# Moving the second pair's transposition, the scale preparation, most FFN weight preparation and the low-part flag into the slots and bursts of the first attention step

A Trainium2 kernel in raw Bass, reviewed for correctness before it was run.

## The reference

~~~python
import numpy as np
import jax
import jax.numpy as jnp
def _softmax(x, axis=-1):
    return jax.nn.softmax(x, axis=axis)
def _gelu(x):
    return jax.nn.gelu(x, approximate=True)
def _silu(x):
    return jax.nn.silu(x)
def _sigmoid(x):
    return jax.nn.sigmoid(x)
def _layernorm(x, axis=-1, eps=1e-05):
    m = jnp.mean(x, axis=axis, keepdims=True)
    v = jnp.var(x, axis=axis, keepdims=True)
    return (x - m) / jnp.sqrt(v + eps)
def _scatter_add(tgt, idx, src, axis=0):
    return tgt.at[idx].add(src)
def _segment_sum(src, seg, n):
    return jax.ops.segment_sum(src, seg, n)
kernel_name = 'mk_seq_postln_d1_jaxref_r8_c81600'
def setup_inputs(seed: int=0):
    np.random.seed(seed)
    _w = jnp.asarray
    def _L0_attn_setup():
        import jax, jax.numpy as jnp
        import numpy as np
        B, N = (2, 256)
        H, R = (8, 64)
        IN_DIM, OUT_DIM = (64, 64)
        D = IN_DIM + OUT_DIM
        INIT = 1.0
        key = jax.random.key(seed)
        k1, k2, k3, k4 = jax.random.split(key, 4)
        x = jax.random.normal(k1, (B, N, D), dtype=jnp.float32)
        Wq = jax.random.normal(k2, (H * R, D), dtype=jnp.float32) * (INIT / np.sqrt(H * R * D))
        Wk = jax.random.normal(k3, (H * R, D), dtype=jnp.float32) * (INIT / np.sqrt(H * R * D))
        Wv = jax.random.normal(k4, (H * D, D), dtype=jnp.float32) * (INIT / np.sqrt(H * D * D))
        Wk = Wk.at[:, -1].set(0.0)
        rows = np.arange(1, H + 1) * D - 1
        Wv = Wv.at[rows, :IN_DIM].set(0.0)
        return {'x': x, 'Wq': Wq, 'Wk': Wk, 'Wv': Wv}
    _L0_attn_in = _L0_attn_setup()
    def _L0_ffn_setup():
        import jax, jax.numpy as jnp
        import numpy as np
        D_IN, D_HID = (128, 512)
        def _ternary(key, shape):
            return jax.random.randint(key, shape, -1, 2).astype(jnp.float32)
        def _tlin(x, w, s):
            return jnp.einsum('bsi,oi->bso', x, w) * s
        key = jax.random.key(seed)
        ks = jax.random.split(key, 12)
        inv = lambda fan: 1.0 / np.sqrt(fan).astype(np.float32)
        return {'x': jax.random.normal(ks[0], (4, 256, D_IN), dtype=jnp.float32), 'w1_w': _ternary(ks[1], (D_HID, D_IN)), 'w1_s': jax.random.uniform(ks[2], (D_HID,), dtype=jnp.float32) * inv(D_IN), 'w2_w': _ternary(ks[3], (D_HID, D_IN)), 'w2_s': jax.random.uniform(ks[4], (D_HID,), dtype=jnp.float32) * inv(D_IN), 'h1_w': _ternary(ks[5], (D_HID, D_HID)), 'h1_s': jax.random.uniform(ks[6], (D_HID,), dtype=jnp.float32) * inv(D_HID), 'h2_w': _ternary(ks[7], (D_HID, D_HID)), 'h2_s': jax.random.uniform(ks[8], (D_HID,), dtype=jnp.float32) * inv(D_HID), 'w3_w': _ternary(ks[9], (D_IN, D_HID)), 'w3_s': jax.random.uniform(ks[10], (D_IN,), dtype=jnp.float32) * inv(D_HID)}
    _L0_ffn_in = _L0_ffn_setup()
    _d = {'L0_attn_x': _L0_attn_in['x'], 'L0_attn_Wq': _L0_attn_in['Wq'], 'L0_attn_Wk': _L0_attn_in['Wk'], 'L0_attn_Wv': _L0_attn_in['Wv'], 'L0_ffn_w1_w': _L0_ffn_in['w1_w'], 'L0_ffn_w1_s': _L0_ffn_in['w1_s'], 'L0_ffn_w2_w': _L0_ffn_in['w2_w'], 'L0_ffn_w2_s': _L0_ffn_in['w2_s'], 'L0_ffn_h1_w': _L0_ffn_in['h1_w'], 'L0_ffn_h1_s': _L0_ffn_in['h1_s'], 'L0_ffn_h2_w': _L0_ffn_in['h2_w'], 'L0_ffn_h2_s': _L0_ffn_in['h2_s'], 'L0_ffn_w3_w': _L0_ffn_in['w3_w'], 'L0_ffn_w3_s': _L0_ffn_in['w3_s']}
    _x0 = _d['L0_attn_x']
    _d['L0_attn_x'] = jax.random.normal(jax.random.fold_in(jax.random.key(seed), 1), (32, 256, 128), dtype=_x0.dtype)
    del _x0
    return _d
def reference(L0_attn_x, L0_attn_Wq, L0_attn_Wk, L0_attn_Wv, L0_ffn_w1_w, L0_ffn_w1_s, L0_ffn_w2_w, L0_ffn_w2_s, L0_ffn_h1_w, L0_ffn_h1_s, L0_ffn_h2_w, L0_ffn_h2_s, L0_ffn_w3_w, L0_ffn_w3_s):
    def _L0_attn_ref(x, Wq, Wk, Wv):
        import jax, jax.numpy as jnp
        import numpy as np
        B, N = (2, 256)
        H, R = (8, 64)
        IN_DIM, OUT_DIM = (64, 64)
        D = IN_DIM + OUT_DIM
        INIT = 1.0
        b, n, d = x.shape
        Q = (x @ Wq.T).reshape(b, n, H, R)
        K = (x @ Wk.T).reshape(b, n, H, R)
        V = (x @ Wv.T).reshape(b, n, H, d)
        attn = jnp.einsum('bnhr,bmhr->bhnm', Q, K)
        attn = jax.nn.softmax(attn, axis=-1)
        out = jnp.einsum('bhnm,bmhd->bnd', attn, V)
        return out
    def _L0_ffn_ref(x, w1_w, w1_s, w2_w, w2_s, h1_w, h1_s, h2_w, h2_s, w3_w, w3_s):
        import jax, jax.numpy as jnp
        import numpy as np
        D_IN, D_HID = (128, 512)
        def _ternary(key, shape):
            return jax.random.randint(key, shape, -1, 2).astype(jnp.float32)
        def _tlin(x, w, s):
            return jnp.einsum('bsi,oi->bso', x, w) * s
        h = jax.nn.silu(_tlin(x, w1_w, w1_s)) * _tlin(x, w2_w, w2_s)
        h = jax.nn.gelu(_tlin(h, h1_w, h1_s), approximate=False)
        h = jax.nn.gelu(_tlin(h, h2_w, h2_s), approximate=False)
        return _tlin(h, w3_w, w3_s)
    x = L0_attn_x
    x = _layernorm(x + _L0_attn_ref(x, L0_attn_Wq, L0_attn_Wk, L0_attn_Wv), axis=-1)
    x = _layernorm(x + _L0_ffn_ref(x, L0_ffn_w1_w, L0_ffn_w1_s, L0_ffn_w2_w, L0_ffn_w2_s, L0_ffn_h1_w, L0_ffn_h1_s, L0_ffn_h2_w, L0_ffn_h2_s, L0_ffn_w3_w, L0_ffn_w3_s), axis=-1)
    return x
_drawn_inputs = setup_inputs
def setup_inputs(seed=0):
    import zlib
    import numpy as np
    out = dict(_drawn_inputs(seed))
    spreads = {}
    factors = {'L0_attn_Wq': 8.0,
     'L0_attn_Wk': 8.0,
     'L0_attn_Wv': 8.0,
     'L0_ffn_w1_w': 8.0,
     'L0_ffn_w1_s': 8.0,
     'L0_ffn_w2_w': 8.0,
     'L0_ffn_w2_s': 8.0,
     'L0_ffn_h1_w': 8.0,
     'L0_ffn_h1_s': 8.0,
     'L0_ffn_h2_w': 8.0,
     'L0_ffn_h2_s': 8.0,
     'L0_ffn_w3_w': 8.0,
     'L0_ffn_w3_s': 8.0}
    for name, (base, spread) in spreads.items():
        noise = np.random.default_rng([zlib.crc32(name.encode()), seed]).standard_normal(out[name].shape)
        drawn = base * np.exp(spread * noise) if base else spread * noise
        out[name] = jnp.asarray(drawn.astype(out[name].dtype))
    for name, factor in factors.items():
        out[name] = (out[name] * factor).astype(out[name].dtype)
    return out
~~~

## The kernel before

This version passed the check below.

Parts that the change does not touch are left out, as marked.

~~~python
from contextlib import ExitStack
import concourse.bass as bass
from concourse import mybir
F32 = mybir.dt.float32
F32R = mybir.dt.float32r
I32 = mybir.dt.int32
ACT = mybir.ActivationFunctionType
ALU = mybir.AluOpType
AX = mybir.AxisListType
P = 128
D = 128
HID = 512
KC = HID // P
EPS = 1e-5
LEAD = 3
LAG = 2
RING = 4
AT1_SLOT = 2
NORM1_SLOT = 3
X1T_SLOT = 4
L1_SLOTS = (5, 6, 7, 8)
L2_SLOT = 9
# ... lines 23 to 25 left out
XT_SLOT = 14
L4_SLOT = 14
YT_SLOT = 15
NORM2_SLOT = 9
TILES_BEFORE = ((0, 1, 2), (3,), (4, 5), (6, 7))
# ... lines 31 to 41 left out
def layer_kernel(nc, x, wq, wk, wv, w1_w, w1_s, w2_w, w2_s, h1_w, h1_s, h2_w, h2_s, w3_w, w3_s, out):
    B, N, _ = x.shape
    H = wv.shape[0] // D
    R = wq.shape[0] // H
    PAIRS = B // 2
    TOK = 2 * N
    TT = TOK // P
    NT = N // P
    J = 2 * H
    VT = TT * H * D // TOK
    V_ORDER = [(0, 0), (1, 0), (0, 1), (1, 1), (2, 0), (3, 0), (2, 1), (3, 1)]
    V_OF_UNIT = {0: 2, H // 2: 4, H: 6, H + H // 2: 8}
# ... lines 54 to 59 left out
    with ExitStack() as ctx:
        def sb(name, shape, dt=F32, at=None):
            return (at or ctx).enter_context(nc.sbuf_tensor(name, shape, dt))
        def sem(name):
            return ctx.enter_context(nc.semaphore(name))
        ident = sb("ident", [P, P])
        minus_half = sb("minus_half", [P, TT])
        NSC = 4 * KC + 2
# ... lines 68 to 112 left out
        bank = [ctx.enter_context(nc.psum_tensor(f"bank{n}", [P, 512], F32)) for n in range(8)]
# ... lines 114 to 118 left out
        AT_BANK = [pj, ff[0]]
        X1T_BANK, YT_BANK, L4_BANK, XT_BANK = ff[1], ff[1], ff[0], pj
        T_FIRST = [pt[0], pt[1], acc, pj, ff[0], ff[1], pt[0], pt[1]]
        V_FIRST = [acc, pj, ff[0], ff[1]]
        V_BANKS = [pj, pt[(L2_SLOT + 1) % 2]]
        T_BANKS = [pj, pt[(L3_SLOT + 1) % 2]]
        PREP_BANK = [sc[0], sc[1], ff[0], ff[1]]
        SCALES_BANK, FLAG_BANK = ff[0], ff[0]
# ... lines 127 to 132 left out
        s_t_mm, s_t_hi, s_t_lo = sem("t_mm"), sem("t_hi"), sem("t_lo")
        s_v_mm, s_v_hi, s_v_lo = sem("v_mm"), sem("v_hi"), sem("v_lo")
        s_sc, s_max, s_exp, s_inv, s_norm = (sem(n) for n in ("scores", "max", "exp", "inv", "norm"))
        s_pt_mm, s_pt_hi, s_pt_lo, s_pv = (sem(n) for n in ("pt_mm", "pt_hi", "pt_lo", "pv"))
        s_acc, s_at, s_radd = sem("acc_copied"), sem("at_mm"), sem("res_added")
# ... lines 138 to 146 left out
        block = ctx.enter_context(nc.Block())
        def steps(eng, step, between):
            step((None, 0), True, True, False, False)
            between()
            step((None, 1), True, True, True, False)
            last = (PAIRS - 3) // 2 * 2
            with eng.Fori(2, last - 1, 2) as r:
                step((r, 0), True, True, True, True)
                step((r, 1), True, True, True, True)
            for i in range(last, PAIRS + 2):
                step((None, i), i < PAIRS, i + 1 < PAIRS, i <= PAIRS, True)
        G_ATT = 4
        PREP = [(a_hi[:, 0:4, :], a_lo[:, 0:4, :]), (a_hi[:, 4:8, :], a_lo[:, 4:8, :]),
                (wv_hi[:, 0:512], wv_lo[:, 0:512]), (wv_hi[:, 512:1024], wv_lo[:, 512:1024]),
                (w1_hi[:, :], w1_lo[:, :]), (w2_hi[:, :], w2_lo[:, :])]
        PREP += [(h1_hi[:, c, :], h1_lo[:, c, :]) for c in range(KC)]
        PREP += [(h2_hi[:, c, :], h2_lo[:, c, :]) for c in range(KC)]
        PREP += [(w3_hi[:, :, :], w3_lo[:, :, :])]
        NPREP = len(PREP)
        FIRST_PREP_SLOT = 2
        def prep_of_slot(j, ffn, cur):
            g = G_ATT + j - FIRST_PREP_SLOT
            return g if cur and not ffn and G_ATT <= g < NPREP else None
        def hold(eng, s, value):
            eng.wait_ge(s, value)
            eng.sem_inc(s_held)
        def prep_bank(g, like):
            b = (PREP_BANK[g] if g < G_ATT else ff[g % 2])[:, :]
            return b.rearrange("p (c n) -> p c n", n=D) if len(like.shape) == 3 else b
        def units(i, j, cur, nxt, ahead):
            if j + ahead < J:
                return [(i, j + ahead)] if cur else []
            return [(plus(i, 1), j + ahead - J)] if nxt else []
        def fills(i, cur, nxt):
            return [(k, i, 4 + k) if k < 4 else (k, plus(i, 1), k - 4)
                    for k in range(2 * KC) if (cur if k < 4 else nxt)]
        def v_cols(n):
            t, half = V_ORDER[n]
            return t, slice(half * TOK, (half + 1) * TOK)
        def v_bank(i, n):
            return V_FIRST[n] if is_first(i) and n < len(V_FIRST) else V_BANKS[n % 2]
        def t_bank(i, h):
            return T_FIRST[h] if is_first(i) else T_BANKS[h % 2]
        def xt_of(i):
            return xt_hi[i[1] % 2], xt_lo[i[1] % 2]
        def alone(f):
            return f[0] is None and f[1] == PAIRS - 1
        def l1_banks(f, c):
            return ((ff[0], ff[1]), (sc[0], sc[1]), (pt[0], pt[1]), (pj, acc))[c] if alone(f) else (ff[0], ff[1])
        def l2_bank(f, o):
            return (ff[0], ff[1], sc[0], sc[1])[o] if alone(f) else ff[o % 2]
        def l3_bank(f, o):
            return (pt[0], pt[1], pj, acc)[o] if alone(f) else ff[o % 2]
        def act_of(f, c):
            return prob[:, c, :, :].rearrange("p t n -> p (t n)") if alone(f) else act32[:, c % 2, :]
        @block.sync
        def _(sp):
# ... lines 204 to 207 left out
            for n, s in enumerate((w1_s, w2_s, h1_s, h2_s)):
                sp.dma_start(scales_in[n * KC:(n + 1) * KC, :], s.rearrange("(c p) -> c p", p=P)).then_inc(s_wf, 16)
            for n in (4 * KC, 4 * KC + 1):
                sp.dma_start(scales_in[n:n + 1, :], w3_s.rearrange("(a p) -> a p", a=1)).then_inc(s_wf, 16)
            sp.dma_start(w1_in[:, :, :], w1_w.rearrange("(c p) d -> p c d", p=P)).then_inc(s_wf, 16)
            sp.dma_start(w2_in[:, :, :], w2_w.rearrange("(c p) d -> p c d", p=P)).then_inc(s_wf, 16)
            sp.dma_start(h1_in[:, :, :], h1_w.rearrange("(c p) d -> p c d", p=P)).then_inc(s_wf, 16)
            sp.dma_start(h2_in[:, :, :], h2_w.rearrange("(c p) d -> p c d", p=P)).then_inc(s_wf, 16)
            sp.dma_start(w3_in[:, :], w3_w).then_inc(s_wf, 16)
            sp.dma_start(res[:, :, :], x_rows[0]).then_inc(s_res, 16)
            for i in (1, 2):
                sp.wait_ge(s_xt_mm, i)
                sp.dma_start(x_in[:, :, :], x_rows[i]).then_inc(s_xin, 16)
            def step(i, cur, nxt, ffn, tail):
                if ffn and cur:
                    sp.wait_ge(s_x1, count(i, 1, 0))
# ... lines 224 to 233 left out
        def _(pool):
            nc.gpsimd.memset(ident[:, :], 0.0).then_inc(s_zero, 1)
            nc.gpsimd.memset(minus_half[:, :], -0.5).then_inc(s_zero, 1)
            pool.wait_ge(s_zero, 1)
            nc.gpsimd.affine_select(out=ident[:, :], in_=ident[:, :], compare_op=ALU.not_equal, fill=1.0,
                                    base=0, pattern=[[-1, P]], channel_multiplier=1).then_inc(s_ident, 1)
            def norm(i, j):
                pool.wait_ge(s_inv, count(i, J, j + 1))
                nc.gpsimd.tensor_tensor(prob[:, j % RING, :, :], prob[:, j % RING, :, :],
                                        inv_total[:, j % RING, :].unsqueeze(2).to_broadcast([P, NT, N]),
                                        ALU.mult).then_inc(s_norm, 1)
            def lo_part(f, c, hi, lo, s_in, s_lo):
                pool.wait_ge(s_in, count(f, KC, c + 1))
# ... lines 247 to 258 left out
            for j in range(LEAD - 1):
                norm((None, 0), j)
            def step(i, cur, nxt, ffn, tail):
                f, g = plus(i, -1), plus(i, -2)
                for j in range(J):
# ... lines 264 to 290 left out
        def _(act):
            def copy(dst, src):
                return nc.scalar.activation(dst, src, ACT.Copy)
            def prep(g):
                act.wait_ge(s_prep_mm, g + 1)
                copy(PREP[g][0], prep_bank(g, PREP[g][0])).then_inc(s_prep_hi, 1)
            def xt_part(i):
                act.wait_ge(s_xt_mm, count(i, 1, 1))
                copy(xt_of(i)[0][:, :], XT_BANK[:, :]).then_inc(s_xt_hi, 1)
            def t_part(i, h):
                act.wait_ge(s_t_mm, count(i, H, h + 1))
                copy(t_hi[:, h, :], t_bank(i, h)[:, :]).then_inc(s_t_hi, 1)
            def v_part(i, n):
                t, cols = v_cols(n)
                act.wait_ge(s_v_mm, count(i, VT, n + 1))
                copy(v_hi[:, t, cols], v_bank(i, n)[:, :]).then_inc(s_v_hi, 1)
            def acc_copy(i, b):
                act.wait_ge(s_pv, count(i, J, (b + 1) * H))
                if b == 0:
                    need(act, s_silu, count(i, KC, 0))
                else:
                    need(act, s_yt_mm, count(i, 1, 0))
                copy(at, acc[:, b * N:(b + 1) * N]).then_inc(s_acc, 1)
            def exp(i, j):
                act.wait_ge(s_max, count(i, J, j + 1))
                need(act, s_pt_mm, count(i, J, j - RING + 1))
                for nt in range(NT):
# ... lines 318 to 321 left out
            def pt_part(i, j):
                act.wait_ge(s_pt_mm, count(i, J, j + 1))
                need(act, s_pv, count(i, J, j - RING + 1))
                copy(pt_hi[:, j % RING, :, :], pt[j % 2].rearrange("p (t n) -> p t n", n=N)).then_inc(s_pt_hi, 1)
            def tanh(f, c):
                act.wait_ge(s_z1, count(f, KC, c + 1))
                if c == 0:
                    act.wait_ge(s_at, count(f, 2, 2))
                else:
                    act.wait_ge(s_silu, count(f, KC, c))
                nc.scalar.activation(tanh_out[:, :], l1_banks(f, c)[0][:, :], ACT.Tanh,
                                     scale=half_s1[:, c:c + 1]).then_inc(s_tanh, 1)
            def l1_hi(f, c):
                act.wait_ge(s_gate, count(f, KC, c + 1))
                copy(odd_hi[:, c, :], act_of(f, c)).then_inc(s_1hi, 1)
            def gelu(f, c, n_scale, bank_of, s_mm, s_prior_lo, n_prior, s_out):
                act.wait_ge(s_mm, count(f, KC, c + 1))
                if not alone(f):
                    act.wait_ge(s_prior_lo, count(f, KC, n_prior))
                nc.scalar.activation(act_of(f, c), bank_of(f, c)[:, :], ACT.Gelu,
                                     scale=scales[:, n_scale * KC + c:n_scale * KC + c + 1]).then_inc(s_out, 1)
            prep(0)
            prep(1)
            xt_part((None, 0))
            prep(2)
            prep(3)
            first = (None, 0)
            for h in range(6):
                t_part(first, h)
            exp(first, 0)
            t_part(first, 6)
            exp(first, 1)
            t_part(first, 7)
            v_part(first, 0)
            exp(first, 2)
            for n in range(1, 4):
                v_part(first, n)
            xt_part((None, 1))
            act.wait_ge(s_scales_mm, 1)
            copy(scales[:, :], SCALES_BANK[:, 0:NSC]).then_inc(s_scales, 1)
            def step(i, cur, nxt, ffn, tail):
                f, i1, i2 = plus(i, -1), plus(i, 1), plus(i, 2)
                for j in range(J):
                    g = prep_of_slot(j - 1, ffn, cur)
                    if g is not None:
                        prep(g)
                    after_burst = j - 1 in (L2_SLOT, L3_SLOT)
                    if cur and not after_burst:
                        pt_part(i, j)
                    if ffn and alone(f) and j in L1_SLOTS:
                        tanh(f, j - L1_SLOTS[0])
                    if ffn and j - 1 in L1_SLOTS:
                        l1_hi(f, j - 1 - L1_SLOTS[0])
                    if ffn and not alone(f) and j in L1_SLOTS:
                        tanh(f, j - L1_SLOTS[0])
                    if ffn and j == LAG - 1:
                        acc_copy(f, 1)
                    if ffn and j == X1T_SLOT:
                        act.wait_ge(s_x1t_mm, count(f, 1, 1))
                        copy(x1t_hi[:, :], X1T_BANK[:, :]).then_inc(s_x1t_hi, 1)
                    for pair, u in units(i, j, cur, nxt, LEAD):
                        if j not in (L2_SLOT, L3_SLOT):
                            exp(pair, u)
                    if cur and after_burst:
                        pt_part(i, j)
                    if j == L2_SLOT:
                        tiles = fills(i, cur, nxt)
                        for c in range(KC):
                            for k, pair, n in tiles:
                                if c == 0 and k == (1 if ffn else 2):
                                    for unit in units(i, j, cur, nxt, LEAD):
                                        exp(*unit)
                                    acc_copy(i, 0)
                                if k in TILES_BEFORE[c]:
                                    v_part(pair, n)
                            if ffn:
                                gelu(f, c, 2, l2_bank, s_l2, *((s_1lo, KC - 1 + c) if c < 2 else (s_2lo, c - 1)), s_gelu2)
                    if j == L3_SLOT:
                        for c in range(KC):
                            for h in TILES_BEFORE[c] if nxt else ():
                                if h == (1 if ffn else 2):
                                    exp(i, j + LEAD)
                                t_part(i1, h)
                            if cur and not nxt and c == 0:
                                exp(i, j + LEAD)
                            if ffn:
                                gelu(f, c, 3, l3_bank, s_l3, *((s_2lo, KC - 1 + c) if c < 2 else (s_3lo, c - 1)), s_gelu3)
                    if cur and exists(i2) and j == XT_SLOT:
                        xt_part(i2)
                    if ffn and j == L4_SLOT:
                        act.wait_ge(s_l4, count(f, 1, 1))
                        if cur:
                            act.wait_ge(s_at, count(i, 2, 1))
                        nc.scalar.activation(yt[:, :], L4_BANK[:, :], ACT.Copy,
                                             scale=scales[:, 4 * KC:4 * KC + 1]).then_inc(s_yt, 1)
            steps(act, step, lambda: None)
        @block.vector
        def _(dve):
            def minus(dst, src, hi):
                return nc.vector.tensor_tensor(dst, src, hi.bitcast(F32), ALU.subtract)
            def prep(g):
                hi, lo = PREP[g]
                dve.wait_ge(s_prep_hi, g + 1)
                minus(lo, prep_bank(g, lo), hi).then_inc(s_prep_lo, 1)
            def largest_lo(g):
                lo = PREP[g][1]
                dve.wait_ge(s_prep_lo, g + 1)
                nc.vector.tensor_reduce(lo_max[:, g - G_ATT:g - G_ATT + 1], lo.bitcast(F32),
                                        AX.X if len(lo.shape) == 2 else AX.XY,
                                        ALU.max, apply_absolute_value=True).then_inc(s_lomax, 1)
            def xt_part(i):
                hi, lo = xt_of(i)
                dve.wait_ge(s_xt_hi, count(i, 1, 1))
# ... lines 435 to 438 left out
            def v_part(i, n):
                t, cols = v_cols(n)
                dve.wait_ge(s_v_hi, count(i, VT, n + 1))
                minus(v_lo[:, t, cols], v_bank(i, n)[:, :], v_hi[:, t, cols]).then_inc(s_v_lo, 1)
            def row_max(i, j):
                dve.wait_ge(s_sc, count(i, J, j + 1))
                nc.vector.tensor_reduce(neg_max[:, j % RING, :], sc[j % 2].rearrange("p (t m) -> p t m", m=N),
                                        AX.X, ALU.max, negate=True).then_inc(s_max, 1)
            def inverse(i, j):
                dve.wait_ge(s_exp, count(i, J, j + 1))
                nc.vector.reciprocal(inv_total[:, j % RING, :], total[:, j % RING, :]).then_inc(s_inv, 1)
            def res_add(i, b):
                dve.wait_ge(s_at, count(i, 2, b + 1))
# ... lines 452 to 456 left out
            def stats(i, src, tiles, stat, mv, s_src, n_src, s_st, s_mv):
                dve.wait_ge(s_src, n_src)
                for t in tiles:
                    nc.vector.bn_stats(stat[:, t, :], src[:, t, :]).then_inc(s_st, 1)
                for t in tiles:
                    hold(dve, s_st, count(i, TT, t + 1))
                    nc.vector.bn_aggr(mv[:, t, :], stat[:, t, :]).then_inc(s_mv, 1)
            def stats_res(i, b):
                stats(i, res, range(NT * b, NT * (b + 1)), stats1, mv1, s_radd, count(i, 2, b + 1), s_st1, s_mv1)
# ... lines 466 to 480 left out
            def gate(f, c):
# ... lines 482 to 488 left out
                else:
                    dve.wait_ge(s_1lo, count(f, KC, c - 1))
                nc.vector.scalar_tensor_tensor(out=a32, in0=tanh_out[:, :], scalar=1.0,
                                               in1=z1[:, :], op0=ALU.add, op1=ALU.mult).then_inc(s_silu, 1)
                dve.wait_ge(s_silu, count(f, KC, c + 1))
                dve.wait_ge(s_z2, count(f, KC, c + 1))
                nc.vector.scalar_tensor_tensor(out=a32, in0=z2[:, :], scalar=half_s12[:, c:c + 1],
                                               in1=a32, op0=ALU.mult, op1=ALU.mult).then_inc(s_gate, 1)
            def hi_part(f, c, hi, lo, s_in, s_hi, s_lo):
                dve.wait_ge(s_in, count(f, KC, c + 1))
                nc.vector.tensor_copy(hi[:, c, :], act_of(f, c)).then_inc(s_hi, 1)
                if alone(f):
                    dve.wait_ge(s_hi, count(f, KC, c + 1))
                    minus(lo[:, c, :], act_of(f, c), hi[:, c, :]).then_inc(s_lo, 1)
            first = (None, 0)
            prep(0)
            prep(1)
            xt_part(first)
            prep(2)
            prep(3)
            for h in range(6):
                t_part(first, h)
            row_max(first, 0)
            row_max(first, 1)
            t_part(first, 6)
            inverse(first, 0)
            t_part(first, 7)
            row_max(first, 2)
            inverse(first, 1)
            for n in range(4):
                v_part(first, n)
            xt_part((None, 1))
            dve.wait_ge(s_scales, 1)
            nc.vector.tensor_scalar(half_s1[:, :], scales[:, 0:KC], 0.5, None, ALU.mult).then_inc(s_halves, 1)
            dve.wait_ge(s_halves, 1)
            nc.vector.tensor_tensor(half_s12[:, :], half_s1[:, :], scales[:, KC:2 * KC], ALU.mult).then_inc(s_halves, 1)
            dve.wait_ge(s_halves, 2)
            def step(i, cur, nxt, ffn, tail):
                f, g, i1, i2 = (plus(i, n) for n in (-1, -2, 1, 2))
                for j in range(J):
                    for pair, u in units(i, j, cur, nxt, LEAD):
                        row_max(pair, u)
                    for pair, u in units(i, j, cur, nxt, LEAD - 1):
                        inverse(pair, u)
                    group = prep_of_slot(j - 1, ffn, cur)
                    if group is not None:
                        prep(group)
                    if ffn and j == NORM1_SLOT:
                        norm1(f)
# ... lines 538 to 540 left out
                    if cur:
                        dve.wait_ge(s_pt_hi, count(i, J, j + 1))
                        minus(pt_lo[:, j % RING, :, :], pt[j % 2].rearrange("p (t n) -> p t n", n=N),
                              pt_hi[:, j % RING, :, :]).then_inc(s_pt_lo, 1)
                    if group is not None:
                        largest_lo(group)
                    if ffn and j == X1T_SLOT:
                        dve.wait_ge(s_x1t_hi, count(f, 1, 1))
                        minus(x1t_lo[:, :], X1T_BANK[:, :], x1t_hi[:, :]).then_inc(s_x1t_lo, 1)
                    if ffn and j in L1_SLOTS:
                        gate(f, j - L1_SLOTS[0])
                    if j == L2_SLOT:
                        tiles = fills(i, cur, nxt)
                        for c in range(KC):
                            for k, pair, n in tiles:
                                if k in TILES_BEFORE[c]:
                                    v_part(pair, n)
                                if tail and c == 0 and k == 1:
                                    stats_y(g)
                            if tail and not cur and c == 0:
                                stats_y(g)
                            if ffn:
                                hi_part(f, c, even_hi, even_lo, s_gelu2, s_2hi, s_2lo)
                    if cur and j == AT0_SLOT:
                        res_add(i, 0)
                    if j == L3_SLOT:
                        for c in range(KC):
                            for h in TILES_BEFORE[c] if nxt else ():
                                t_part(i1, h)
                            if ffn:
                                hi_part(f, c, odd_hi, odd_lo, s_gelu3, s_3hi, s_3lo)
                    if cur and exists(i2) and j == XT_SLOT:
                        xt_part(i2)
                    if cur and j == STATS1_SLOT:
                        stats_res(i, 0)
                    if ffn and j == YT_SLOT:
                        dve.wait_ge(s_yt_mm, count(f, 1, 1))
                        need(dve, s_yfree, count(f, 16, 0))
                        nc.vector.tensor_tensor(y[:, :, :], YT_BANK.rearrange("p (t d) -> p t d", d=D),
                                                x1[:, :, :], ALU.add).then_inc(s_yadd, 1)
            def flag():
                dve.wait_ge(s_lomax, NPREP - G_ATT)
                nc.vector.tensor_reduce(lo_max[:, 15:16], lo_max[:, 0:NPREP - G_ATT], AX.X, ALU.max).then_inc(s_lomax, 1)
                dve.wait_ge(s_flagt, 1)
                nc.vector.tensor_reduce(lo_flag[0:1, 0:1], FLAG_BANK[0:1, 0:P], AX.X, ALU.max).then_inc(s_flag, 1)
            steps(dve, step, flag)
        @block.tensor
        def _(pe):
            mm, turn = nc.tensor.matmul, nc.tensor.transpose
            any_lo = []
            def three(dst, w_hi, w_lo, m_hi, m_lo, start, stop):
                mm(dst, w_hi, m_hi, start=start, stop=False)
                mm(dst, w_hi, m_lo, start=False, stop=False)
                return mm(dst, w_lo, m_hi, start=False, stop=stop)
            def turns(dst, blocks, s_out):
                for n, b in enumerate(blocks):
                    last = turn(dst[:, n * P:(n + 1) * P], b, ident[:, :])
                last.then_inc(s_out, 1)
            def turn_x(i):
                pe.wait_ge(s_xin, count(i, 16, 16))
                turns(XT_BANK, [x_in[:, t, :] for t in range(TT)], s_xt_mm)
            def project_t(i, h):
                hi, lo = xt_of(i)
# ... lines 604 to 623 left out
            def turn_prob(i, j):
# ... lines 625 to 629 left out
                if j == L2_SLOT + 1:
                    pe.wait_ge(s_v_lo, count(i, VT, VT + 4 if exists(plus(i, 1)) else VT))
                if j == L3_SLOT + 1 and exists(plus(i, 1)):
                    pe.wait_ge(s_t_lo, count(plus(i, 1), H, H))
# ... lines 634 to 636 left out
            def times_v(i, j):
                b, h = j // H, j % H
                pe.wait_ge(s_pt_lo, count(i, J, j + 1))
                if j in V_OF_UNIT:
                    pe.wait_ge(s_v_lo, count(i, VT, V_OF_UNIT[j]))
                if h == 0:
                    need(pe, s_acc, count(i, 2, b))
# ... lines 644 to 680 left out
            def layer23(f, between, w_hi, w_lo, m_hi, m_lo, prior, s_parts, s_gelu, s_out, with_lo):
                for o in range(KC):
# ... lines 683 to 688 left out
                    layer(ff[o % 2][:, :], [w_hi[:, c, cols] for c in range(KC)],
                          [w_lo[:, c, cols] for c in range(KC)], [m_hi[:, c, :] for c in range(KC)],
                          [m_lo[:, c, :] for c in range(KC)], with_lo,
                          s_parts if o == 0 else None, count(f, KC, 1),
                          lambda: between(2 * o + 1)).then_inc(s_out, 1)
            def layer_wide(f, bank_of, w_hi, w_lo, m_hi, m_lo, s_parts, s_out, with_lo):
                for c in range(KC):
# ... lines 696 to 707 left out
            def layer4(f, with_lo):
                if not alone(f):
                    pe.wait_ge(s_gelu3, count(f, KC, 3))
                layer(L4_BANK[:, :], [w3_hi[:, c, :] for c in range(KC)], [w3_lo[:, c, :] for c in range(KC)],
# ... lines 712 to 714 left out
            for g in range(2):
                for h in range(4):
                    last = mm(PREP_BANK[g][:, h * D:(h + 1) * D], wq_in[:, 4 * g + h, :], wk_in[:, 4 * g + h, :],
                              start=True, stop=True)
                last.then_inc(s_prep_mm, 1)
            first = (None, 0)
            pe.wait_ge(s_ident, 1)
            turn_x(first)
            pe.wait_ge(s_wv, 16)
            for g in range(2):
                turns(PREP_BANK[2 + g], [wv_in[:, 4 * g + h, :] for h in range(4)], s_prep_mm)
            blocks = [[w1_in[:, c, :] for c in range(KC)], [w2_in[:, c, :] for c in range(KC)]]
            for w in (h1_in, h2_in):
                blocks += [[w[:, o, c * P:(c + 1) * P] for o in range(KC)] for c in range(KC)]
            blocks += [[w3_in[:, c * P:(c + 1) * P] for c in range(KC)]]
            pe.wait_ge(s_prep_lo, 2)
            pe.wait_ge(s_xt_lo, 1)
            for h in range(6):
                if h == 4:
                    pe.wait_ge(s_prep_lo, G_ATT)
                project_t(first, h)
            scores(first, 0)
            scores(first, 1)
            project_t(first, 6)
            project_t(first, 7)
            scores(first, 2)
            for n in range(4):
                pe.wait_ge(s_t_lo, 3 + n)
                project_v(first, n)
            pe.wait_ge(s_v_lo, 2)
            turn_x((None, 1))
            pe.wait_ge(s_v_lo, 3)
            pe.wait_ge(s_wf, 16 * 11)
            turn(SCALES_BANK[:, 0:NSC], scales_in[:, :], ident[0:NSC, 0:NSC]).then_inc(s_scales_mm, 1)
            def step(i, cur, nxt, ffn, tail):
                f, i1, i2 = plus(i, -1), plus(i, 1), plus(i, 2)
                for j in range(J):
                    for pair, u in units(i, j, cur, nxt, LEAD):
                        scores(pair, u)
                    if cur:
                        turn_prob(i, j)
                    if ffn and j == AT1_SLOT:
                        need(pe, s_yt, count(f, 1, 0))
                        turn_attention(f, 1)
                    if j >= LAG and cur:
                        times_v(i, j - LAG)
                    if j < LAG and ffn:
                        times_v(f, j - LAG + J)
                    g = prep_of_slot(j, ffn, cur)
                    if g is not None:
                        if g < G_ATT + 2:
                            pe.wait_ge(s_scales, 1)
                            pe.wait_ge(s_v_lo, 4)
                        else:
                            pe.wait_ge(s_prep_lo, g - 1)
                        turns(prep_bank(g, bank[0][:, :]), blocks[g - G_ATT], s_prep_mm)
                    if ffn and j == X1T_SLOT:
                        pe.wait_ge(s_x1, count(f, 1, 1))
                        need(pe, s_yadd, count(f, 1, 0))
                        turns(X1T_BANK, [x1[:, t, :] for t in range(TT)], s_x1t_mm)
                    if ffn and j in L1_SLOTS:
                        either(lambda w: layer1(f, j - L1_SLOTS[0], w))
                    if j == L2_SLOT:
                        def values(place):
                            for k, pair, n in fills(i, cur, nxt):
                                if k == place:
                                    if k == 0 and nxt:
                                        pe.wait_ge(s_xt_lo, count(i1, 1, 1))
                                    elif k == 0:
                                        pe.wait_ge(s_t_lo, count(i, H, H - 1))
                                    elif k == 1:
                                        pe.wait_ge(s_pt_lo, count(i, J, j))
                                    else:
                                        pe.wait_ge(s_v_lo, count(i, VT, k + 3))
                                    project_v(pair, n)
                        if ffn and alone(f):
                            either(lambda w: layer_wide(f, l2_bank, h1_hi, h1_lo, odd_hi, odd_lo, s_1lo, s_l2, w))
                        elif ffn:
                            either(lambda w: layer23(f, values, h1_hi, h1_lo, odd_hi, odd_lo, ((s_silu, KC), (s_gate, KC)),
                                                     s_1lo, s_gelu2, s_l2, w))
                        else:
                            for k in range(2 * KC):
                                values(k)
                    if cur and j == AT0_SLOT:
                        pe.wait_ge(s_v_lo, count(i, VT, VT + 3 if nxt else VT - 1))
                        turn_attention(i, 0)
                    if j == L3_SLOT:
                        def heads(h):
                            if nxt:
                                if h == 0:
                                    pe.wait_ge(s_radd, count(i, 2, 1))
                                elif h == 1:
                                    pe.wait_ge(s_pt_lo, count(i, J, j))
                                else:
                                    pe.wait_ge(s_t_lo, count(i1, H, h - 1))
                                project_t(i1, h)
                        if ffn and alone(f):
                            either(lambda w: layer_wide(f, l3_bank, h2_hi, h2_lo, even_hi, even_lo, s_2lo, s_l3, w))
                        elif ffn:
                            either(lambda w: layer23(f, heads, h2_hi, h2_lo, even_hi, even_lo,
                                                     ((s_gelu2, KC - 1), (s_gelu2, KC)),
                                                     s_2lo, s_gelu3, s_l3, w))
                        else:
                            for h in range(2 * KC):
                                heads(h)
                    if cur and exists(i2) and j == XT_SLOT:
                        pe.wait_ge(s_t_lo, count(i1, H, H - 1))
                        turn_x(i2)
                    if ffn and j == L4_SLOT:
                        either(lambda w: layer4(f, w))
                    if ffn and j == YT_SLOT:
                        pe.wait_ge(s_yt, count(f, 1, 1))
                        turns(YT_BANK, [yt[:, t * P:(t + 1) * P] for t in range(TT)], s_yt_mm)
            def flag():
                pe.wait_ge(s_lomax, NPREP - G_ATT + 1)
                pe.wait_ge(s_prep_lo, NPREP)
                turn(FLAG_BANK[0:1, 0:P], lo_max[:, 15:16], ident[:, :]).then_inc(s_flagt, 1)
                pe.wait_ge(s_flag, 1)
                any_lo.append(pe.value_load(lo_flag[0:1, 0:1].bitcast(I32)))
            steps(pe, step, flag)
_INS = ["L0_attn_x", "L0_attn_Wq", "L0_attn_Wk", "L0_attn_Wv", "L0_ffn_w1_w", "L0_ffn_w1_s", "L0_ffn_w2_w",
        "L0_ffn_w2_s", "L0_ffn_h1_w", "L0_ffn_h1_s", "L0_ffn_h2_w", "L0_ffn_h2_s", "L0_ffn_w3_w", "L0_ffn_w3_s"]
def kernel(**inputs):
    import numpy as np
    import concourse.bacc as bacc
    from concourse.bass_utils import run_bass_kernel_spmd
    nc = bacc.Bacc("TRN2", target_bir_lowering=False, num_devices=1)
    arrays, args = {}, []
    for name in _INS:
        a = np.ascontiguousarray(inputs[name])
        arrays[f"in_{name}"] = a
        args.append(nc.dram_tensor(f"in_{name}", a.shape, mybir.dt.from_np(a.dtype), kind="ExternalInput").ap())
    shape = arrays["in_L0_attn_x"].shape
    args.append(nc.dram_tensor("out_x", shape, F32, kind="ExternalOutput").ap())
    layer_kernel(nc, *args)
    r = run_bass_kernel_spmd(nc, [arrays], core_ids=[0])
    return r.results[0]["out_x"]
~~~

## The change

The change shortens the prologue and fills idle time in the first step, where no FFN work runs yet. The transposition of pair 1 and the scale columns moves from the prologue to slot 1. Weight groups 4 to 6 keep slots 2 to 4, and groups 7 to 14 are interleaved with the V and T projection bursts, one group after every second tile. The reduction that decides whether weight low parts matter is spread over late slots of step 0, so that only the register load stays between steps 0 and 1.

~~~diff
--- before.py
+++ after.py
@@ -162,12 +162,14 @@
         PREP += [(h1_hi[:, c, :], h1_lo[:, c, :]) for c in range(KC)]
         PREP += [(h2_hi[:, c, :], h2_lo[:, c, :]) for c in range(KC)]
         PREP += [(w3_hi[:, :, :], w3_lo[:, :, :])]
         NPREP = len(PREP)
-        FIRST_PREP_SLOT = 2
+        START_SLOT = 1
+        PREP_SLOTS = {2: G_ATT, 3: G_ATT + 1, 4: G_ATT + 2}
         def prep_of_slot(j, ffn, cur):
-            g = G_ATT + j - FIRST_PREP_SLOT
-            return g if cur and not ffn and G_ATT <= g < NPREP else None
+            return PREP_SLOTS.get(j) if cur and not ffn else None
+        def prep_of_tile(j, k, ffn):
+            return G_ATT + 3 + (j == L3_SLOT) * KC + k // 2 if not ffn and k % 2 == 1 else None
         def hold(eng, s, value):
             eng.wait_ge(s, value)
             eng.sem_inc(s_held)
         def prep_bank(g, like):
@@ -355,11 +357,8 @@
             v_part(first, 0)
             exp(first, 2)
             for n in range(1, 4):
                 v_part(first, n)
-            xt_part((None, 1))
-            act.wait_ge(s_scales_mm, 1)
-            copy(scales[:, :], SCALES_BANK[:, 0:NSC]).then_inc(s_scales, 1)
             def step(i, cur, nxt, ffn, tail):
                 f, i1, i2 = plus(i, -1), plus(i, 1), plus(i, 2)
                 for j in range(J):
                     g = prep_of_slot(j - 1, ffn, cur)
@@ -383,8 +382,12 @@
                         if j not in (L2_SLOT, L3_SLOT):
                             exp(pair, u)
                     if cur and after_burst:
                         pt_part(i, j)
+                    if cur and not ffn and j == START_SLOT:
+                        xt_part(i1)
+                        act.wait_ge(s_scales_mm, 1)
+                        copy(scales[:, :], SCALES_BANK[:, 0:NSC]).then_inc(s_scales, 1)
                     if j == L2_SLOT:
                         tiles = fills(i, cur, nxt)
                         for c in range(KC):
                             for k, pair, n in tiles:
@@ -393,16 +396,20 @@
                                         exp(*unit)
                                     acc_copy(i, 0)
                                 if k in TILES_BEFORE[c]:
                                     v_part(pair, n)
+                                    if prep_of_tile(j, k, ffn):
+                                        prep(prep_of_tile(j, k, ffn))
                             if ffn:
                                 gelu(f, c, 2, l2_bank, s_l2, *((s_1lo, KC - 1 + c) if c < 2 else (s_2lo, c - 1)), s_gelu2)
                     if j == L3_SLOT:
                         for c in range(KC):
                             for h in TILES_BEFORE[c] if nxt else ():
                                 if h == (1 if ffn else 2):
                                     exp(i, j + LEAD)
                                 t_part(i1, h)
+                                if prep_of_tile(j, h, ffn):
+                                    prep(prep_of_tile(j, h, ffn))
                             if cur and not nxt and c == 0:
                                 exp(i, j + LEAD)
                             if ffn:
                                 gelu(f, c, 3, l3_bank, s_l3, *((s_2lo, KC - 1 + c) if c < 2 else (s_3lo, c - 1)), s_gelu3)
@@ -516,14 +523,20 @@
             row_max(first, 2)
             inverse(first, 1)
             for n in range(4):
                 v_part(first, n)
-            xt_part((None, 1))
-            dve.wait_ge(s_scales, 1)
-            nc.vector.tensor_scalar(half_s1[:, :], scales[:, 0:KC], 0.5, None, ALU.mult).then_inc(s_halves, 1)
-            dve.wait_ge(s_halves, 1)
-            nc.vector.tensor_tensor(half_s12[:, :], half_s1[:, :], scales[:, KC:2 * KC], ALU.mult).then_inc(s_halves, 1)
-            dve.wait_ge(s_halves, 2)
+            def flag_by_partition():
+                dve.wait_ge(s_lomax, NPREP - G_ATT)
+                nc.vector.tensor_reduce(lo_max[:, 15:16], lo_max[:, 0:NPREP - G_ATT], AX.X, ALU.max).then_inc(s_lomax, 1)
+            def flag():
+                dve.wait_ge(s_flagt, 1)
+                nc.vector.tensor_reduce(lo_flag[0:1, 0:1], FLAG_BANK[0:1, 0:P], AX.X, ALU.max).then_inc(s_flag, 1)
+            def halves():
+                dve.wait_ge(s_scales, 1)
+                nc.vector.tensor_scalar(half_s1[:, :], scales[:, 0:KC], 0.5, None, ALU.mult).then_inc(s_halves, 1)
+                dve.wait_ge(s_halves, 1)
+                nc.vector.tensor_tensor(half_s12[:, :], half_s1[:, :], scales[:, KC:2 * KC], ALU.mult).then_inc(s_halves, 1)
+                dve.wait_ge(s_halves, 2)
             def step(i, cur, nxt, ffn, tail):
                 f, g, i1, i2 = (plus(i, n) for n in (-1, -2, 1, 2))
                 for j in range(J):
                     for pair, u in units(i, j, cur, nxt, LEAD):
@@ -554,8 +567,11 @@
                         for c in range(KC):
                             for k, pair, n in tiles:
                                 if k in TILES_BEFORE[c]:
                                     v_part(pair, n)
+                                    if prep_of_tile(j, k, ffn):
+                                        prep(prep_of_tile(j, k, ffn))
+                                        largest_lo(prep_of_tile(j, k, ffn))
                                 if tail and c == 0 and k == 1:
                                     stats_y(g)
                             if tail and not cur and c == 0:
                                 stats_y(g)
@@ -566,10 +582,20 @@
                     if j == L3_SLOT:
                         for c in range(KC):
                             for h in TILES_BEFORE[c] if nxt else ():
                                 t_part(i1, h)
+                                if prep_of_tile(j, h, ffn):
+                                    prep(prep_of_tile(j, h, ffn))
+                                    largest_lo(prep_of_tile(j, h, ffn))
                             if ffn:
                                 hi_part(f, c, odd_hi, odd_lo, s_gelu3, s_3hi, s_3lo)
+                    if cur and not ffn and j == START_SLOT:
+                        xt_part(i1)
+                        halves()
+                    if cur and not ffn and j == L3_SLOT + 1:
+                        flag_by_partition()
+                    if cur and not ffn and j == J - 1:
+                        flag()
                     if cur and exists(i2) and j == XT_SLOT:
                         xt_part(i2)
                     if cur and j == STATS1_SLOT:
                         stats_res(i, 0)
@@ -577,14 +603,9 @@
                         dve.wait_ge(s_yt_mm, count(f, 1, 1))
                         need(dve, s_yfree, count(f, 16, 0))
                         nc.vector.tensor_tensor(y[:, :, :], YT_BANK.rearrange("p (t d) -> p t d", d=D),
                                                 x1[:, :, :], ALU.add).then_inc(s_yadd, 1)
-            def flag():
-                dve.wait_ge(s_lomax, NPREP - G_ATT)
-                nc.vector.tensor_reduce(lo_max[:, 15:16], lo_max[:, 0:NPREP - G_ATT], AX.X, ALU.max).then_inc(s_lomax, 1)
-                dve.wait_ge(s_flagt, 1)
-                nc.vector.tensor_reduce(lo_flag[0:1, 0:1], FLAG_BANK[0:1, 0:P], AX.X, ALU.max).then_inc(s_flag, 1)
-            steps(dve, step, flag)
+            steps(dve, step, lambda: None)
         @block.tensor
         def _(pe):
             mm, turn = nc.tensor.matmul, nc.tensor.transpose
             any_lo = []
@@ -740,13 +761,25 @@
             scores(first, 2)
             for n in range(4):
                 pe.wait_ge(s_t_lo, 3 + n)
                 project_v(first, n)
-            pe.wait_ge(s_v_lo, 2)
-            turn_x((None, 1))
-            pe.wait_ge(s_v_lo, 3)
-            pe.wait_ge(s_wf, 16 * 11)
-            turn(SCALES_BANK[:, 0:NSC], scales_in[:, :], ident[0:NSC, 0:NSC]).then_inc(s_scales_mm, 1)
+            def prep(g):
+                if g < G_ATT + 2:
+                    pe.wait_ge(s_scales, 1)
+                    pe.wait_ge(s_v_lo, 4)
+                else:
+                    pe.wait_ge(s_prep_lo, g - 1)
+                turns(prep_bank(g, bank[0][:, :]), blocks[g - G_ATT], s_prep_mm)
+            def start():
+                pe.wait_ge(s_v_lo, 2)
+                turn_x((None, 1))
+                pe.wait_ge(s_v_lo, 3)
+                pe.wait_ge(s_wf, 16 * 11)
+                turn(SCALES_BANK[:, 0:NSC], scales_in[:, :], ident[0:NSC, 0:NSC]).then_inc(s_scales_mm, 1)
+            def flag():
+                pe.wait_ge(s_lomax, NPREP - G_ATT + 1)
+                pe.wait_ge(s_prep_lo, NPREP)
+                turn(FLAG_BANK[0:1, 0:P], lo_max[:, 15:16], ident[:, :]).then_inc(s_flagt, 1)
             def step(i, cur, nxt, ffn, tail):
                 f, i1, i2 = plus(i, -1), plus(i, 1), plus(i, 2)
                 for j in range(J):
                     for pair, u in units(i, j, cur, nxt, LEAD):
@@ -761,14 +794,13 @@
                     if j < LAG and ffn:
                         times_v(f, j - LAG + J)
                     g = prep_of_slot(j, ffn, cur)
                     if g is not None:
-                        if g < G_ATT + 2:
-                            pe.wait_ge(s_scales, 1)
-                            pe.wait_ge(s_v_lo, 4)
-                        else:
-                            pe.wait_ge(s_prep_lo, g - 1)
-                        turns(prep_bank(g, bank[0][:, :]), blocks[g - G_ATT], s_prep_mm)
+                        prep(g)
+                    if cur and not ffn and j == START_SLOT:
+                        start()
+                    if cur and not ffn and j == J - 2:
+                        flag()
                     if ffn and j == X1T_SLOT:
                         pe.wait_ge(s_x1, count(f, 1, 1))
                         need(pe, s_yadd, count(f, 1, 0))
                         turns(X1T_BANK, [x1[:, t, :] for t in range(TT)], s_x1t_mm)
@@ -794,8 +826,10 @@
                                                      s_1lo, s_gelu2, s_l2, w))
                         else:
                             for k in range(2 * KC):
                                 values(k)
+                                if cur and prep_of_tile(j, k, ffn):
+                                    prep(prep_of_tile(j, k, ffn))
                     if cur and j == AT0_SLOT:
                         pe.wait_ge(s_v_lo, count(i, VT, VT + 3 if nxt else VT - 1))
                         turn_attention(i, 0)
                     if j == L3_SLOT:
@@ -816,23 +850,22 @@
                                                      s_2lo, s_gelu3, s_l3, w))
                         else:
                             for h in range(2 * KC):
                                 heads(h)
+                                if cur and prep_of_tile(j, h, ffn):
+                                    prep(prep_of_tile(j, h, ffn))
                     if cur and exists(i2) and j == XT_SLOT:
                         pe.wait_ge(s_t_lo, count(i1, H, H - 1))
                         turn_x(i2)
                     if ffn and j == L4_SLOT:
                         either(lambda w: layer4(f, w))
                     if ffn and j == YT_SLOT:
                         pe.wait_ge(s_yt, count(f, 1, 1))
                         turns(YT_BANK, [yt[:, t * P:(t + 1) * P] for t in range(TT)], s_yt_mm)
-            def flag():
-                pe.wait_ge(s_lomax, NPREP - G_ATT + 1)
-                pe.wait_ge(s_prep_lo, NPREP)
-                turn(FLAG_BANK[0:1, 0:P], lo_max[:, 15:16], ident[:, :]).then_inc(s_flagt, 1)
+            def load_flag():
                 pe.wait_ge(s_flag, 1)
                 any_lo.append(pe.value_load(lo_flag[0:1, 0:1].bitcast(I32)))
-            steps(pe, step, flag)
+            steps(pe, step, load_flag)
 _INS = ["L0_attn_x", "L0_attn_Wq", "L0_attn_Wk", "L0_attn_Wv", "L0_ffn_w1_w", "L0_ffn_w1_s", "L0_ffn_w2_w",
         "L0_ffn_w2_s", "L0_ffn_h1_w", "L0_ffn_h1_s", "L0_ffn_h2_w", "L0_ffn_h2_s", "L0_ffn_w3_w", "L0_ffn_w3_s"]
 def kernel(**inputs):
     import numpy as np
~~~

## The check

The check is the build for the chip, then a run in the instruction-level simulator with its race detector on. The run must end, and the outputs must be finite and agree with the reference within bounds. The ways it can end:

A. it passes
B. a data race: two accesses to the same memory (SBUF, PSUM or DRAM) that nothing orders, a PSUM bank conflict among them
C. a semaphore race: a wait that different increments can meet, or an increment or clear that is not ordered with a wait and can change what the wait sees
D. deadlock or hang: instructions wait on each other for ever, whether the build finds the cycle, the simulator stops, or the run times out
E. NaN or inf turns up in an output or on the way
F. wrong values: finite, but they differ from the reference by more than the check allows
G. a read of memory that was never written or still holds another tile's data, or an access out of bounds
H. the build refuses the kernel: no space, an operand or instruction that the hardware rules do not allow, or a check of the builder such as low-precision accumulation
I. the chip stops the program with an error

## The review, before the run

Constants: J=16, KC=4, VT=8, PAIRS=16, NPREP=6+4+4+1=15, G_ATT=4.

**Which steps run the new code.** `cur and not ffn` holds only in step 0. Step 17 also has `ffn` False. There the PE is guarded by `if cur and prep_of_tile(...)`, `fills` is empty, and the T loop is `() ` without `nxt`. No stray prep runs.

**Group coverage.** `PREP_SLOTS` gives 4, 5, 6. L2 with k=1,3,5,7 gives 7 to 10, and L3 gives 11 to 14. Every group occurs once, in ascending order, on PE, ACT and DVE. The counted waits `s_prep_mm >= g+1`, `s_prep_hi >= g+1` and `s_prep_lo >= g+1` therefore stay matched.

**Banks ff[0], ff[1].** Group g uses `ff[g % 2]`. For g>=6 the PE waits `s_prep_lo >= g - 1`, so group g-2 has been read. Group 4 waits `s_scales` (scales in ff[0]) and groups 4 and 5 wait `s_v_lo >= 4` (last V tiles of the prologue). The flag transpose into ff[0] waits `s_prep_lo >= 15`, which frees group 14. AT_BANK[1] reuses ff[0] only in step 1, after `load_flag` has waited `s_flag`.

**Bank pj.** `turn_x((None, 1))` waits `s_v_lo >= 2`, which frees V tile 1. The next writer, `values(0)` at slot 9, waits `s_xt_lo` for pair 1.

**Burst order.** PE runs V0, V1, P7, V2, V3, P8 and so on. V2 waits V0's low part, and P9 waits P7's. ACT runs v0, v1, p7, exp(12), `acc_copy`, v2. DVE runs v0, v1, p7, largest_lo(7), v2. The inputs of exp(12) and `acc_copy` are issued on PE before the burst (scores 12 and times_v 7). The L3 burst has the same pattern with exp(L3_SLOT+3). No cycle.

**Slot 1.** PE issues scores 4 and turn_prob 1 before `start()`. ACT finishes pt_part 1 and exp 4 before `xt_part`. DVE finishes row_max 4 and pt_lo 1 before `xt_part` and `halves()`. SP needs only `s_xt_mm` 1 to load x_in for pair 1. PE first needs `s_scales` at slot 2. No cycle.

**Flag chain.** L3_SLOT is not shown. However, `exp(i, j + LEAD)` in the last pair must not exceed unit 15, so L3_SLOT <= 12 and `flag_by_partition` runs by slot 13. It waits `s_lomax` 11, the number of groups, and raises it to 12. PE waits 12 at slot 14, and DVE's final reduction waits `s_flagt` at slot 15. At slot 13 DVE needs nothing from PE's slot 14. Each of these semaphores has a single producing engine.

**Scales and halves.** DVE waits `s_halves` 1 and then 2, which covers the same-engine read-after-write that the Trainium skill's VectorE page says draining alone does not make safe. ACT reads `half_s1` only from step 1 on, after waiting on later DVE increments.

**Weights.** `start()` still waits all 11 weight DMAs (`16 * 11`) before any group from 4 on is read. PE waits all low parts in `flag()` before step 1 uses them.

**Least trusted place.** PE used to pass `s_v_lo >= 2` before `turn_prob(0, 0)`, which implied that all T tiles had been evacuated. Now turn_prob 0 and 1 write pt[0] and pt[1] before that wait, while T tiles 6 and 7 lived there. Part of `turn_prob` is not shown. The DVE prologue puts `t_part(first, 6)` before `inverse(first, 0)`, and `t_part(first, 7)` before `inverse(first, 1)`. Norms 0 and 1 wait those inverses, and turn_prob must wait the norms to read prob. In-order DVE completion therefore orders both banks. scores 3 to 5 need T tiles only up to 5, which the prologue's `3 + n` waits already cover.

**Staging overlay.** A second doubt is staging memory, because the allocation lines are omitted. scales_in is now read after slot 0's pt writes, and h1_in as late as slot 9. w3_in was already read at slot 12, so staging under FFN-only buffers remains safe. An overlay with `pt_hi` or `at` would not be.

**Numerics.** Operands and arithmetic are unchanged. No new buffer is read before it is written.

Chances: A 87, B 6, C 1, D 3, E 0.5, F 1, G 1, H 0.5, I 0.

Forecast: A

## The result

The version passed the check.

## Which parts matter

Each of these was run through the same check:

- the change without its part at lines 570 to 586 (from `if ffn:`) of the kernel before: deadlocked ("DeadlockException: Deadlock detected! / simulate(): machine quiescent with 64 timeline(s) still parked — deadlock: /   core 0 I-187: parked on SemWait { wait: SyncWait { sync_type: semaphore, id: 130, ant_name: Some("inv"), wait_mode: sem_ge_imm, wait_value: Some(13), wait_reg: None }, receive_overhead_ns: 35 }")

## Why

The change moves work between positions in three instruction streams, so the counted waits must still meet their increments in the new order. Read as pair times units plus n, `count` gives the numbers below; its definition is left out.

**Slot 1.** In step 0, PE's `start()` transposes pair 1. ACT then runs `xt_part(i1)` and copies the scales, and DVE runs `xt_part(i1)` and `halves()`. PE issues `scores` 4 and `turn_prob` 1 before `start()`. The DVE result that ACT's printed lines wait for there is `row_max` 4, which opens DVE's slot 1. No engine waits there for something that stands later in another engine's order.

**What the left-out part shows.** The run without lines 570 to 586 keeps the removal of `xt_part((None, 1))` from DVE's prologue but loses the slot 1 call. That run parked an instruction on `inv` at 13. Among the printed lines only Pool's `norm` waits on `s_inv`, and 13 stands for unit 12 of pair 0.

In code order the holder is DVE's `inverse` of unit 12, at slot 10 (10 + LEAD - 1). DVE reaches it only after the slot 9 burst. There DVE's `v_part` waits on ACT's, which waits on PE. PE's `values(0)` stands before them all at `pe.wait_ge(s_xt_lo, count(i1, 1, 1))`, which is 2.

The increment to 2 is the missing DVE call. DVE's next `xt_part` is at XT_SLOT, 14, which it cannot reach. At slot 9 DVE has issued `inverse` up to unit 11, so `s_inv` is 12, and this fits the message. The chain is therefore a lost producer, not a circular order in the new version. The message shows one waiter out of 64, so the other links come from the code.

**Groups in the bursts.** `PREP_SLOTS` yields 4, 5 and 6. `prep_of_tile` yields 7 to 10 at L2_SLOT and 11 to 14 at L3_SLOT. PE, ACT and DVE all take them in that order, those in the bursts each after an odd tile. Banks alternate as `ff[g % 2]`, and `pe.wait_ge(s_prep_lo, g - 1)` means that group g-2 has been read. For group 6 a wait one lower could let PE overwrite group 4 before DVE's subtraction has read it; in the bursts the tile waits already give that order (not run). In the V burst, taking groups 7 and 8 on PE only after tile k=4, with ACT still taking group 7 after tile k=1, would block: PE's tile k=4 waits for the low part of tile k=2, which ACT takes after the group (not run).

**The flag.** DVE waits `s_lomax` for 11 groups and raises it to 12 at L3_SLOT + 1. PE waits for 12 at slot 14, and DVE finishes at slot 15 on `s_flagt`. `pe.wait_ge(s_prep_lo, NPREP)` frees ff[0] for the flag transpose. `load_flag` waits `s_flag` before step 1, whose `turn_attention(f, 1)` writes ff[0] again. Putting DVE's first reduction at slot 15 beside the second would deadlock: PE's `flag()` waits for it at slot 14, and DVE's `xt_part(i2)` at slot 14 waits, through ACT, for PE's `turn_x(i2)`, which stands after `flag()` (not run). Putting PE's `flag()` before its own transposes of the last group would deadlock too (not run).

**pt[0] and pt[1].** PE no longer passes `s_v_lo >= 2` before `turn_prob` 0. DVE's prologue has `t_part(first, 6)` before `inverse(first, 0)` and `t_part(first, 7)` before `inverse(first, 1)`, and Pool's norms wait for those inverses. Swapping either pair would remove that protection (not run).

**Not settled.** The inner lines of `turn_prob`, the staging allocations and L3_SLOT are left out. The passing run covers them, but no run isolates them. The left-out part also touches the flag and perhaps the L3 `prep` calls on DVE. The value 13 points to slot 9 and does not test those.

## On a chip

The simulator pass does not show that moving this work shortens the run on a chip; nothing shown measures it. The Trainium skill's PSUM page says that the hardware does not arbitrate when two engines meet in one bank and quadrant, so the reuse of ff[0], ff[1] and the pt banks rests on semaphore waits, some of which are in lines left out.

## The review in hindsight

The forecast was right. The deciding step was treating each engine's order separately: groups listed as 4 to 14 on three engines, then slot 1, the bursts and the flag chain placed in code order, with their waits.

The line on bank pj, "The next writer, `values(0)` at slot 9, waits `s_xt_lo` for pair 1", names the very wait at which the run with a part left out must have stopped. The review used that wait only as a guard for the bank. It did not add that the moved DVE call is now the only producer of that increment before slot 14.

The place it trusted least was sound. Its argument through the inverses and norms closed the gap left by the removed early wait with lines of the DVE prologue, and it said openly that part of `turn_prob` had to be inferred. Its statement that ACT reads `half_s1` after later DVE increments also holds, since `exp` in slot 2 waits on a `row_max` that DVE issues after `halves()`.

## What to carry to other kernels

When work moves out of a prologue into a loop step, find every wait on its increment and check that each engine's share arrives before that wait in its own order. Here dropping part of the move on one engine left a consumer waiting for ever, and the printed waiter stood several waits away from the missing increment. Turn a parked wait value into a unit number and a slot, then walk back through the producers to the first one that never ran.
